# A change to a kernel

A Trainium2 kernel in Tile for eight cores. Each change is traced through the code before it is run; then its result is given, and at the end why.

## The inputs

From the reference program:

~~~python
kernel_name = 'mk_sandwich_d1_jaxref_r8_c21502'
~~~

The reference program's inputs, by name, type and shape, before any split over the cores:

~~~text
L0_attn_hidden_states: bfloat16 [2, 512, 512]
L0_attn_Wq: bfloat16 [512, 4096]
L0_attn_bq: bfloat16 [4096]
L0_attn_Wk: bfloat16 [512, 4096]
L0_attn_bk: bfloat16 [4096]
L0_attn_Wv: bfloat16 [512, 4096]
L0_attn_bv: bfloat16 [4096]
L0_attn_Wo: bfloat16 [4096, 512]
L0_attn_bo: bfloat16 [512]
L0_attn_gq: bfloat16 [4096]
L0_attn_gk: bfloat16 [4096]
L0_ffn_W_base: bfloat16 [512, 512]
L0_ffn_b_base: bfloat16 [512]
L0_ffn_W_gate: bfloat16 [8, 512]
L0_ffn_W_thr: bfloat16 [1, 512]
L0_ffn_b_thr: bfloat16 [1]
L0_ffn_A: bfloat16 [8, 16, 512]
L0_ffn_B: bfloat16 [8, 512, 16]
~~~

## The kernel

This version passes the check below. Lines that stand in the diff are not repeated here, as marked.

~~~python
import concourse.bass as bass
from concourse import mybir
from concourse.masks import make_identity
AF = mybir.ActivationFunctionType
ALU = mybir.AluOpType
AX = mybir.AxisListType
# ... lines 7 to 12 stand in the diff
        "L0_attn_Wq": (None, ALL8),
        "L0_attn_Wk": (None, ALL8),
        "L0_attn_Wv": (None, ALL8),
        "L0_attn_bq": (ALL8,),
        "L0_attn_bk": (ALL8,),
        "L0_attn_bv": (ALL8,),
        "L0_attn_gq": (ALL8,),
        "L0_attn_gk": (ALL8,),
    }
def kernel(tc, ins, outs):
    nc = tc.nc
    out = outs[0]
    x = ins["L0_attn_hidden_states"]
    W = {n: ins["L0_attn_W" + n] for n in "qkvo"}
    B, T, D, H = 2, 512, 512, 4
    SC = 128.0 ** -0.5
# ... lines 29 to 43 stand in the diff
        wbl = cp.tile([128, 4, 512], BF, name="wbl")
        al = cp.tile([128, 512], BF, name="al")
        gl = cp.tile([9, 512], BF, name="gl")
        bl = cp.tile([128, 4, 8, 16], BF, name="bl")
        bthr = cp.tile([128, 1], BF, name="bthr")
        def wload(t, w):
# ... lines 50 to 259 stand in the diff
        x1 = cp.tile([128, D], F32, name="x1")
        nc.vector.tensor_add(x1[:], yn[:], xown[:])
# ... lines 262 to 277 stand in the diff
        nc.vector.reduce_max(out=gm[:], in_=ph[:, 128:136], axis=AX.X)
        nc.vector.tensor_scalar_mul(gm[:], gm[:], -1.0)
        ge = cp.tile([128, 8], F32, name="ge")
        gs = cp.tile([128, 1], F32, name="gs")
        th = cp.tile([128, 1], F32, name="th")
        nc.scalar.activation(out=th[:], in_=ph[:, 136:137], func=AF.Tanh, scale=0.5, bias=bth[:, 0:1])
        nc.scalar.activation(out=ge[:], in_=ph[:, 128:136], func=AF.Exp, bias=gm[:, 0:1], scale=1.0, accum_out=gs[:])
        nc.vector.tensor_scalar(out=th[:], in0=th[:], scalar1=1.0, scalar2=0.0625, op0=ALU.add, op1=ALU.mult)
        nc.vector.reciprocal(out=gs[:], in_=gs[:])
        wg = cp.tile([128, 8], F32, name="wg")
        nc.vector.tensor_scalar(out=wg[:], in0=ge[:], scalar1=gs[:, 0:1], scalar2=th[:, 0:1], op0=ALU.mult, op1=ALU.subtract)
        nc.vector.tensor_scalar_max(wg[:], wg[:], 0.0)
        ws = cp.tile([128, 1], F32, name="ws")
        nc.vector.reduce_sum(out=ws[:], in_=wg[:], axis=AX.X)
        wz = cp.tile([128, 1], F32, name="wz")
        nc.vector.tensor_scalar(out=wz[:], in0=ws[:], scalar1=0.0, scalar2=None, op0=ALU.is_equal)
        nc.vector.tensor_add(ws[:], ws[:], wz[:])
        nc.vector.reciprocal(out=ws[:], in_=ws[:])
        nc.vector.tensor_scalar(out=wg[:], in0=wg[:], scalar1=ws[:, 0:1], scalar2=2.0, op0=ALU.mult, op1=ALU.mult)
# ... lines 297 to 303 stand in the diff
        nc.tensor.matmul(pb[:], hwT[:], bT[:], start=False, stop=True)
        mv, rs = layernorm_stats(pb[:], "f")
        fn = cp.tile([128, D], BF, name="fn")
        nc.vector.tensor_scalar(out=fn[:], in0=pb[:], scalar1=mv[:, 0:1], scalar2=rs[:, 0:1], op0=ALU.subtract, op1=ALU.mult)
        x2 = cp.tile([128, D], BF, name="x2")
        nc.vector.tensor_add(x2[:], fn[:], x1[:])
        og = cp.tile([128, 8, D], BF, name="og")
        with tc.collective(replica_groups=GROUPS, shared_outs=[og[:]], sems=1) as cc:
            (r,) = cc.sems
            i = cc.remote_dma_broadcast_einops(og[:], x2[:], remote_sem=r, repeat="R p f -> S p R f")
# ... lines 314 to 316 stand in the diff
~~~

## The check

Each version is built for the chip and then run in the instruction-level simulator with its race detector on. The run must end, and the outputs must be finite and agree with the reference within bounds. A version can fail by a data race, a semaphore race, a deadlock, NaN or inf, wrong values, a read of memory that it has not written, or a refusal by the build. The simulator fills memory that was never written with NaN and refuses most reads of bytes that still belong to an earlier tile. Tile gives a tile its slot at its first write; tiles of one tag take their slots in the order in which the code first writes them, while other ready work may be reordered; a deadlock over slots is found when the kernel is built.

## Change 1, to the kernel above

~~~diff
--- before.py
+++ after.py
@@ -7,6 +7,7 @@
 BF = mybir.dt.bfloat16
 F32 = mybir.dt.float32
 ALL8 = ("core_a", "core_b", "hbm")
+SAFE = 64.0
 GROUPS = [list(range(8))]
 def input_shard_spec():
     return {
@@ -29,15 +30,13 @@
     with (
         tc.sbuf_pool(name="const", bufs=1) as cp,
         tc.sbuf_pool(name="work", bufs=3) as wp,
-        tc.psum_pool(name="psum", bufs=1) as pp,
     ):
         xt = [cp.tile([128, 4, D], BF, name=f"xt{b}") for b in range(B)]
         wq = cp.tile([128, 4, 512], BF, name="wq")
         wk = cp.tile([128, 4, 512], BF, name="wk")
         wv = cp.tile([128, 4, 512], BF, name="wv")
         wo = cp.tile([128, 32, 512], BF, name="wo")
-        prm = cp.tile([16, 128], BF, name="prm")
-        bvr = cp.tile([1, 512], BF, name="bvr")
+        prm = cp.tile([20, 128], BF, name="prm")
         bor = cp.tile([1, 512], BF, name="bor")
         bbr = cp.tile([1, 512], BF, name="bbr")
         xown = cp.tile([128, D], BF, name="xown")
@@ -50,210 +49,309 @@
             nc.sync.dma_start(out=t[:], in_=w[:, :].rearrange("(c p) n -> p c n", p=128))
         for c in range(4):
             nc.sync.dma_start(out=xt[0][:, c, :], in_=x[0, c * 128:(c + 1) * 128, :])
-        for i, n in enumerate(("bq", "bk", "gq", "gk")):
+        wload(wq, W["q"])
+        for i, n in enumerate(("bq", "bk", "gq", "gk", "bv")):
             nc.sync.dma_start(out=prm[4 * i:4 * i + 4, :], in_=ins["L0_attn_" + n][:].rearrange("(h d) -> h d", h=4))
-        wload(wq, W["q"])
         wload(wk, W["k"])
         nc.sync.dma_start(out=xt[1][:], in_=x[1].rearrange("(c p) d -> p c d", p=128))
         wload(wv, W["v"])
-        nc.sync.dma_start(out=bvr[:], in_=ins["L0_attn_bv"][:].unsqueeze(0))
-        nc.sync.dma_start(out=bor[:], in_=ins["L0_attn_bo"][:].unsqueeze(0))
-        nc.sync.dma_start(out=bbr[:], in_=ins["L0_ffn_b_base"][:].unsqueeze(0))
         pid = nc.sync.partition_id()
-        for b in range(B):
-            nc.sync.dma_start(out=xown[64 * b:64 * b + 64, :], in_=x[b, bass.ds(pid * 64, 64), :])
-        nc.sync.dma_start(out=wbl[:], in_=ins["L0_ffn_W_base"][:, :].rearrange("(c p) d -> p c d", p=128))
-        nc.sync.dma_start(out=al[:], in_=ins["L0_ffn_A"][:, :, :].rearrange("e r d -> (e r) d"))
-        nc.sync.dma_start(out=gl[0:8, :], in_=ins["L0_ffn_W_gate"][:, :])
-        nc.sync.dma_start(out=gl[8:9, :], in_=ins["L0_ffn_W_thr"][:, :])
-        nc.sync.dma_start(out=bthr[:], in_=ins["L0_ffn_b_thr"][:].unsqueeze(0).broadcast_to([128, 1]))
-        wo_v = W["o"][:, :].rearrange("(c p) n -> p c n", p=128)
-        for g in range(4):
-            nc.sync.dma_start(out=wo[:, 8 * g:8 * g + 8, :], in_=wo_v[:, 8 * g:8 * g + 8, :])
-        for oc in range(4):
-            nc.sync.dma_start(out=bl[:, oc], in_=ins["L0_ffn_B"][:, oc * 128:(oc + 1) * 128, :].rearrange("e o r -> o e r"))
+        late = []
         ident = cp.tile([128, 128], BF, name="ident")
         make_identity(nc, ident[:])
-        ones = cp.tile([128, 128], BF, name="ones")
+        ones = cp.tile([128, 512], BF, name="ones")
         nc.vector.memset(ones[:], 1.0)
         nhalf = cp.tile([128, 8], F32, name="nhalf")
         nc.vector.memset(nhalf[:], -0.5)
-        pv = pp.tile([128, 16], BF, name="pprm", tag="t", bufs=2)
-        nc.tensor.transpose(pv[:], prm[:], ident[0:16, 0:16])
-        par = cp.tile([128, 16], F32, name="par")
-        nc.vector.tensor_copy(out=par[:], in_=pv[:])
-        gqk = cp.tile([128, 4], F32, name="gqk")
-        nc.vector.tensor_mul(gqk[:], par[:, 8:12], par[:, 12:16])
-        def layernorm_stats(src, name, rows=128):
+        def layernorm_stats(src, name):
             st = wp.tile([128, 6], F32, name="st_" + name, tag="st")
-            mv = wp.tile([128, 2], F32, name="mv_" + name, tag="mv")
-            rs = wp.tile([128, 1], F32, name="rs_" + name, tag="rs")
-            ve = wp.tile([128, 1], F32, name="ve_" + name, tag="ve")
+            mv = wp.tile([128, 2], F32, name="mv_" + name, tag="mv", bufs=6)
+            rs = wp.tile([128, 1], F32, name="rs_" + name, tag="rs", bufs=6)
             nc.vector.bn_stats(out=st[:], in_=src)
             nc.vector.bn_aggr(out=mv[:], in_=st[:])
-            nc.vector.tensor_scalar_add(ve[:], mv[:, 1:2], 1e-5)
-            nc.gpsimd.tensor_tensor(out=rs[:], in0=ve[:], in1=nhalf[:, 0:1], op=ALU.pow)
+            nc.gpsimd.scalar_tensor_tensor(out=rs[:], in0=mv[:, 1:2], scalar=1e-5, in1=nhalf[:, 0:1], op0=ALU.add, op1=ALU.pow)
             return mv, rs
         xnT = [cp.tile([128, 4, T], BF, name=f"xnT{b}") for b in range(B)]
-        def ln_in(b):
-            for c in range(4):
-                mv, rs = layernorm_stats(xt[b][:, c, :], "x")
-                xn = wp.tile([128, D], BF, name="xn")
-                nc.vector.tensor_scalar(out=xn[:], in0=xt[b][:, c, :], scalar1=mv[:, 0:1], scalar2=rs[:, 0:1],
-                                        op0=ALU.subtract, op1=ALU.mult)
-                pt = pp.tile([128, 4, 128], BF, name="pxT", tag="t", bufs=2)
-                for k in range(4):
-                    nc.tensor.transpose(pt[:, k, :], xn[:, k * 128:(k + 1) * 128], ident[:])
-                nc.scalar.copy(out=xnT[b][:, :, c * 128:(c + 1) * 128], in_=pt[:])
-        qT = [[None] * H for _ in range(B)]
-        kT = [[None] * H for _ in range(B)]
-        vv = [None] * B
-        rq = [None] * B
-        rk = [None] * B
-        bvb = cp.tile([128, 512], BF, name="bvb")
-        def proj_qk(b):
-            ss = pp.tile([128, 8], F32, name="ss", tag="y", bufs=1)
-            for w, wt, dst in ((0, wq, qT), (1, wk, kT)):
+        qT = [[cp.tile([128, 512], BF, name=f"q{b}{h}") for h in range(H)] for b in range(B)]
+        kT = [[cp.tile([128, 512], BF, name=f"k{b}{h}") for h in range(H)] for b in range(B)]
+        qS = [[cp.tile([128, 512], BF, name=f"qs{b}{h}") for h in range(H)] for b in range(B)]
+        vv = [cp.tile([128, 4, H, 129], BF, name=f"v{b}") for b in range(B)]
+        rr = [cp.tile([128, 8], F32, name=f"rr{b}") for b in range(B)]
+        rks = [cp.tile([128, 4], F32, name=f"rks{b}") for b in range(B)]
+        cnt = [cp.tile([128, 1], F32, name=f"cnt{b}") for b in range(B)]
+        par = cp.tile([128, 20], F32, name="par")
+        gqk = cp.tile([128, 4], F32, name="gqk")
+        gsq = cp.tile([128, 8, 2], BF, name="gsq")
+        flag = cp.tile([1, 1], mybir.dt.int32, name="flag")
+        for b in range(B):
+            nc.vector.memset(vv[b][:, :, :, 128:129], 1.0)
+        nc.vector.memset(gsq[:], 1.0)
+        with tc.psum_pool(name="ps1", bufs=1) as pp:
+            pw = pp.tile([128, 512], F32, name="pwarm", tag="ss", bufs=1)
+            for i in range(9):
+                nc.tensor.matmul(pw[:], ones[:, 0:128], ones[:], start=True, stop=True)
+            def ln_in(b):
+                mvs = []
+                for c in range(4):
+                    mvs.append(layernorm_stats(xt[b][:, c, :], "x"))
+                for c in range(4):
+                    mv, rs = mvs[c]
+                    xn = wp.tile([128, D], BF, name="xn")
+                    if b == 0:
+                        nc.vector.tensor_scalar(out=xn[:], in0=xt[b][:, c, :], scalar1=mv[:, 0:1], scalar2=rs[:, 0:1],
+                                                op0=ALU.subtract, op1=ALU.mult)
+                    else:
+                        nm = wp.tile([128, 1], F32, name="nmr", tag="nmr")
+                        nc.gpsimd.scalar_tensor_tensor(out=nm[:], in0=mv[:, 0:1], scalar=-1.0, in1=rs[:], op0=ALU.mult, op1=ALU.mult)
+                        nc.gpsimd.tensor_scalar(out=xn[:], in0=xt[b][:, c, :], scalar1=rs[:, 0:1], scalar2=nm[:, 0:1],
+                                                op0=ALU.mult, op1=ALU.add)
+                    pt = pp.tile([128, 4, 128], BF, name="pxT", tag="t", bufs=2)
+                    for k in range(4):
+                        nc.tensor.transpose(pt[:, k, :], xn[:, k * 128:(k + 1) * 128], ident[:])
+                    nc.scalar.copy(out=xnT[b][:, :, c * 128:(c + 1) * 128], in_=pt[:])
+            def params():
+                pv = pp.tile([128, 20], BF, name="pprm", tag="t", bufs=2)
+                nc.tensor.transpose(pv[:], prm[:], ident[0:20, 0:20])
+                nc.vector.tensor_copy(out=par[:], in_=pv[:])
+                nc.vector.tensor_mul(gqk[:], par[:, 8:12], par[:, 12:16])
+                nc.vector.tensor_mul(gsq[:, :, 1], par[:, 8:16], par[:, 8:16])
+            pend_ss = []
+            def flush_ss(keep):
+                while len(pend_ss) > keep:
+                    pend_ss.pop(0)()
+            def proj_qk(b):
+                ss = pp.tile([128, 2, 4, H, 2], F32, name="ss", tag="ss", bufs=1)
+                for w, wt in ((0, wq), (1, wk)):
+                    for h in range(H):
+                        ps = pp.tile([128, 512], F32, name="pproj", tag="s", bufs=4)
+                        for k in range(4):
+                            nc.tensor.matmul(ps[:], wt[:, k, h * 128:(h + 1) * 128], xnT[b][:, k, :], start=(k == 0), stop=(k == 3))
+                        t = (qT, kT)[w][b][h]
+                        if w == 0:
+                            nc.vector.tensor_scalar_add(t[:], ps[:], par[:, h:h + 1])
+                        else:
+                            nc.scalar.activation(out=t[:], in_=ps[:], func=AF.Identity, bias=par[:, 4 + h:5 + h], scale=1.0)
+                        sq = wp.tile([128, 512], BF, name="sq", bufs=4)
+                        if w == 0:
+                            nc.scalar.activation(out=sq[:], in_=t[:], func=AF.Square)
+                        else:
+                            nc.vector.tensor_mul(sq[:], t[:], t[:])
+                        def ssmm(w=w, h=h, sq=sq):
+                            for c in range(4):
+                                nc.tensor.matmul(ss[:, w, c, h, :], sq[:, c * 128:(c + 1) * 128], gsq[:, 4 * w + h, :],
+                                                 start=True, stop=True)
+                        pend_ss.append(ssmm)
+                        flush_ss(2)
+                def finish():
+                    sm = cp.tile([128, 8], F32, name=f"sm{b}")
+                    nc.vector.reduce_sum(out=sm[:], in_=ss[:, :, :, :, 0].rearrange("p w c h -> p (w c) h"), axis=AX.X)
+                    nw = cp.tile([128, 8], F32, name=f"nw{b}")
+                    nc.vector.reduce_max(out=nw[:], in_=ss[:, :, :, :, 1].rearrange("p w c h -> p (w c) h"), axis=AX.X)
+                    sg = cp.tile([128, 8, 8], F32, name=f"sg{b}")
+                    with tc.collective(replica_groups=GROUPS, shared_outs=[sg[:]], sems=1) as cc:
+                        (r,) = cc.sems
+                        i = cc.remote_dma_broadcast_einops(sg[:], sm[:], remote_sem=r, repeat="R p f -> S p R f")
+                        cc.wait_inc(r, i, acquire=[sg[:]])
+                    tot = cp.tile([128, 8], F32, name=f"tot{b}")
+                    red = nc.vector.reduce_sum(out=tot[:], in_=sg[:].rearrange("p r f -> p f r"), axis=AX.X)
+                    nc.vector.tensor_scalar(out=tot[:], in0=tot[:], scalar1=1.0 / 4096.0, scalar2=1e-6, op0=ALU.mult, op1=ALU.add)
+                    nc.gpsimd.tensor_tensor(out=rr[b][:], in0=tot[:], in1=nhalf[:], op=ALU.pow)
+                    bd = cp.tile([128, 8], F32, name=f"bd{b}")
+                    nc.gpsimd.tensor_tensor(out=bd[:], in0=nw[:], in1=rr[b][:], op=ALU.mult)
+                    nc.gpsimd.tensor_tensor(out=bd[:], in0=bd[:], in1=rr[b][:], op=ALU.mult)
+                    okc = cp.tile([128, 8], BF, name=f"okc{b}")
+                    nc.gpsimd.tensor_scalar(out=okc[:], in0=bd[:], scalar1=SAFE / SC, scalar2=None, op0=ALU.is_le)
+                    nc.gpsimd.tensor_scalar(out=rks[b][:], in0=rr[b][:, 4:8], scalar1=SC, scalar2=1.0, op0=ALU.mult, op1=ALU.mult)
+                    return okc, red
+                return finish
+            def scale_q(b, okc):
+                pk = pp.tile([128, 8], F32, name="pok", tag="m", bufs=1)
+                nc.tensor.matmul(pk[:], ones[:, 0:128], okc[:], start=True, stop=True)
+                nc.vector.reduce_sum(out=cnt[b][:], in_=pk[:], axis=AX.X)
+                rqe = cp.tile([128, 4], F32, name=f"rqe{b}")
+                nc.vector.scalar_tensor_tensor(out=rqe[:], in0=cnt[b][:].broadcast_to([128, 4]), scalar=1023.5, in1=rr[b][:, 0:4],
+                                               op0=ALU.is_ge, op1=ALU.mult)
+                hl = cp.tile([128, 2, 4], BF, name=f"hl{b}")
+                nc.vector.tensor_copy(out=hl[:, 0, :], in_=rqe[:])
+                nc.vector.tensor_sub(hl[:, 1, :], rqe[:], hl[:, 0, :])
+                pb = pp.tile([128, 512], F32, name="pbc", tag="m", bufs=1)
+                for c in range(4):
+                    for j in range(2):
+                        nc.tensor.matmul(pb[:, c * 128:(c + 1) * 128], hl[:, j, c:c + 1].broadcast_to([128, 128]), ident[:],
+                                         start=(j == 0), stop=(j == 1))
                 for h in range(H):
-                    ps = pp.tile([128, 512], F32, name="pproj", tag="s", bufs=3)
-                    for k in range(4):
-                        nc.tensor.matmul(ps[:], wt[:, k, h * 128:(h + 1) * 128], xnT[b][:, k, :],
-                                         start=(k == 0), stop=(k == 3))
-                    sq = wp.tile([128, 512], BF, name="sq")
-                    nc.scalar.activation(out=sq[:], in_=ps[:], func=AF.Square, bias=par[:, 4 * w + h:4 * w + h + 1], scale=1.0)
-                    t = cp.tile([128, 512], BF, name=f"qk{w}{b}{h}")
-                    if w == 0:
-                        nc.vector.tensor_scalar(out=t[:], in0=ps[:], scalar1=par[:, h:h + 1], scalar2=gqk[:, h:h + 1],
-                                                op0=ALU.add, op1=ALU.mult)
-                    else:
-                        nc.vector.tensor_scalar_add(t[:], ps[:], par[:, 4 + h:5 + h])
-                    dst[b][h] = t
-                    for c in range(4):
-                        nc.tensor.matmul(ss[:, 4 * w + c:4 * w + c + 1], sq[:, c * 128:(c + 1) * 128], ones[:, 0:1],
-                                         start=(w == 0 and h == 0 and c == 0), stop=(w == 1 and h == H - 1 and c == 3))
-            sm = cp.tile([128, 8], F32, name=f"sm{b}")
-            nc.vector.tensor_copy(out=sm[:], in_=ss[:])
-            sg = cp.tile([128, 8, 8], F32, name=f"sg{b}")
-            with tc.collective(replica_groups=GROUPS, shared_outs=[sg[:]], sems=1) as cc:
-                (r,) = cc.sems
-                i = cc.remote_dma_broadcast_einops(sg[:], sm[:], remote_sem=r, repeat="R p f -> S p R f")
-                cc.wait_inc(r, i, acquire=[sg[:]])
-            tot = cp.tile([128, 8], F32, name=f"tot{b}")
-            nc.vector.reduce_sum(out=tot[:], in_=sg[:].rearrange("p r f -> p f r"), axis=AX.X)
-            nc.vector.tensor_scalar(out=tot[:], in0=tot[:], scalar1=1.0 / 4096.0, scalar2=1e-6, op0=ALU.mult, op1=ALU.add)
-            rr = cp.tile([128, 8], F32, name=f"rr{b}")
-            nc.gpsimd.tensor_tensor(out=rr[:], in0=tot[:], in1=nhalf[:], op=ALU.pow)
-            rqt = cp.tile([128, 4], F32, name=f"rqt{b}")
-            nc.vector.tensor_scalar_mul(rqt[:], rr[:, 0:4], SC)
-            rq[b] = rqt
-            rk[b] = rr
-        def scale_k(b):
-            hi = cp.tile([128, 4], BF, name=f"hi{b}")
-            hif = cp.tile([128, 4], F32, name=f"hif{b}")
-            lo = cp.tile([128, 4], F32, name=f"lo{b}")
-            nc.vector.tensor_copy(out=hi[:], in_=rk[b][:, 4:8])
-            nc.vector.tensor_copy(out=hif[:], in_=hi[:])
-            nc.vector.tensor_sub(lo[:], rk[b][:, 4:8], hif[:])
-            dg = cp.tile([128, 2, 512], BF, name=f"dg{b}")
-            for j, s in enumerate((hif, lo)):
-                for c in range(4):
-                    nc.gpsimd.tensor_scalar(out=dg[:, j, c * 128:(c + 1) * 128], in0=ident[:], scalar1=s[:, c:c + 1],
-                                            scalar2=1.0, op0=ALU.mult, op1=ALU.mult)
-            pb = pp.tile([128, 512], F32, name="prk", tag="s", bufs=3)
-            for j in range(2):
-                nc.tensor.matmul(pb[:], ones[:], dg[:, j, :], start=(j == 0), stop=(j == 1))
-            rkb = cp.tile([128, 512], F32, name=f"rkb{b}")
-            nc.scalar.copy(out=rkb[:], in_=pb[:])
-            for h in range(H):
-                nc.vector.tensor_mul(kT[b][h][:], kT[b][h][:], rkb[:])
-        def proj_v(b):
-            vt = cp.tile([128, 4, 512], BF, name=f"v{b}")
-            for c in range(4):
-                ps = pp.tile([128, 512], F32, name="pproj", tag="s", bufs=3)
+                    nc.vector.scalar_tensor_tensor(out=qS[b][h][:], in0=qT[b][h][:], scalar=gqk[:, h:h + 1], in1=pb[:],
+                                                   op0=ALU.mult, op1=ALU.mult)
+            def proj_v(b, c):
+                ps = pp.tile([128, 512], F32, name="pproj", tag="s", bufs=4)
                 for k in range(4):
                     nc.tensor.matmul(ps[:], xnT[b][:, k, c * 128:(c + 1) * 128], wv[:, k, :], start=(k == 0), stop=(k == 3))
-                nc.vector.tensor_tensor(out=vt[:, c, :], in0=ps[:], in1=bvb[:], op=ALU.add)
-            vv[b] = vt
-        ln_in(0)
-        ps = pp.tile([128, 512], F32, name="pproj", tag="s", bufs=3)
-        nc.tensor.matmul(ps[:], ones[0:1, :], bvr[:], start=True, stop=True)
-        nc.vector.tensor_copy(out=bvb[:], in_=ps[:])
-        proj_qk(0)
-        ln_in(1)
-        proj_qk(1)
-        proj_v(0)
-        scale_k(0)
-        proj_v(1)
-        scale_k(1)
-        snd = [cp.tile([128, 8, 128], BF, name=f"snd{h}") for h in range(H)]
-        rcv = [cp.tile([128, 8, 128], BF, name=f"rcv{h}") for h in range(H)]
+                nc.scalar.copy(out=vv[b][:, c, :, 0:128], in_=ps[:].rearrange("p (h d) -> p h d", h=H))
+            ln_in(0)
+            params()
+            fin0 = proj_qk(0)
+            ln_in(1)
+            flush_ss(0)
+            okc0, red0 = fin0()
+            fin1 = proj_qk(1)
+            proj_v(0, 0)
+            flush_ss(0)
+            okc1, red1 = fin1()
+            for c in range(1, 4):
+                proj_v(0, c)
+            scale_q(0, okc0)
+            for c in range(4):
+                proj_v(1, c)
+            scale_q(1, okc1)
+            okl = cp.tile([128, 1], F32, name="okl")
+            nc.gpsimd.tensor_tensor(out=okl[:], in0=cnt[0][:], in1=cnt[1][:], op=ALU.add)
+            oka = cp.tile([128, 8, 1], F32, name="oka")
+            with tc.collective(replica_groups=GROUPS, shared_outs=[oka[:]], sems=1) as cc:
+                (r,) = cc.sems
+                i = cc.remote_dma_broadcast_einops(oka[:], okl[:], remote_sem=r, repeat="R p f -> S p R f")
+                cc.wait_inc(r, i, acquire=[oka[:]])
+            oks = cp.tile([1, 1], F32, name="oks")
+            nc.vector.reduce_sum(out=oks[:], in_=oka[0:1, :, 0], axis=AX.X)
+            nc.vector.tensor_scalar(out=flag[:], in0=oks[:], scalar1=8 * 2048 - 0.5, scalar2=None, op0=ALU.is_lt)
+        def delayed(dma):
+            tc.add_manual_dep(dma.ins, red1.ins.name, mybir.DependencyInfo(mybir.DependencyClass.Sync, mybir.DependencyReason.DATA),
+                              reason="keep the queues free for the exchange")
+        wo_v = W["o"][:, :].rearrange("(r h p) n -> p h r n", p=128, h=4)
+        wo_t = wo[:].rearrange("p (h r) n -> p h r n", h=4)
+        for h in range(4):
+            for g in range(2):
+                delayed(nc.sync.dma_start(out=wo_t[:, h, 4 * g:4 * g + 4], in_=wo_v[:, h, 4 * g:4 * g + 4]))
+            if h == 0:
+                for b in range(B):
+                    delayed(nc.sync.dma_start(out=xown[64 * b:64 * b + 64, :], in_=x[b, bass.ds(pid * 64, 64), :]))
+                delayed(nc.sync.dma_start(out=bor[:], in_=ins["L0_attn_bo"][:].unsqueeze(0)))
+        delayed(nc.sync.dma_start(out=wbl[:], in_=ins["L0_ffn_W_base"][:, :].rearrange("(c p) d -> p c d", p=128)))
+        delayed(nc.sync.dma_start(out=al[:], in_=ins["L0_ffn_A"][:, :, :].rearrange("e r d -> (e r) d")))
+        delayed(nc.sync.dma_start(out=gl[0:8, :], in_=ins["L0_ffn_W_gate"][:, :]))
+        delayed(nc.sync.dma_start(out=gl[8:9, :], in_=ins["L0_ffn_W_thr"][:, :]))
+        delayed(nc.sync.dma_start(out=bthr[:], in_=ins["L0_ffn_b_thr"][:].unsqueeze(0).broadcast_to([128, 1])))
+        delayed(nc.sync.dma_start(out=bbr[:], in_=ins["L0_ffn_b_base"][:].unsqueeze(0)))
+        for oc in range(4):
+            delayed(nc.sync.dma_start(out=bl[:, oc], in_=ins["L0_ffn_B"][:, oc * 128:(oc + 1) * 128, :].rearrange("e o r -> o e r")))
+        ctx2 = tc.psum_pool(name="ps2", bufs=1, reuse_waits="tile")
+        pp = ctx2.__enter__()
+        snd = [[cp.tile([128, 8, 64], BF, name=f"snd{h}{b}") for b in range(B)] for h in range(H)]
+        rcv = [cp.tile([128, 8, 2, 64], BF, name=f"rcv{h}") for h in range(H)]
         py = pp.tile([128, 512], F32, name="py", tag="y", bufs=1)
-        nc.tensor.matmul(py[:], ones[0:1, :], bor[:], start=True, stop=False)
-        def attn(b, h):
-            pT = wp.tile([128, 4, 512], BF, name="pT", tag="pT", bufs=2)
-            pr = wp.tile([128, 4, 512], BF, name="pr", tag="pr", bufs=2)
-            mx = wp.tile([128, 4], F32, name="mx", tag="mx")
-            nm = wp.tile([128, 4], F32, name="nm", tag="nm")
-            sm = wp.tile([128, 4], F32, name="sm", tag="sm")
-            ri = wp.tile([128, 4], F32, name="ri", tag="ri")
-            dg = wp.tile([128, 4, 128], BF, name="dgq", tag="dgq", bufs=2)
-            for c in range(4):
-                ps = pp.tile([128, 512], F32, name="pscore", tag="s", bufs=3)
-                nc.tensor.matmul(ps[:], qT[b][h][:, c * 128:(c + 1) * 128], kT[b][h][:], start=True, stop=True)
-                nc.vector.reduce_max(out=mx[:, c:c + 1], in_=ps[:], axis=AX.X)
-                nc.vector.scalar_tensor_tensor(out=nm[:, c:c + 1], in0=mx[:, c:c + 1], scalar=-1.0, in1=rq[b][:, c:c + 1],
-                                               op0=ALU.mult, op1=ALU.mult)
-                nc.scalar.activation(out=pr[:, c, :], in_=ps[:], func=AF.Exp, scale=rq[b][:, c:c + 1],
-                                     bias=nm[:, c:c + 1], accum_out=sm[:, c:c + 1])
-                nc.vector.reciprocal(out=ri[:, c:c + 1], in_=sm[:, c:c + 1])
-                nc.gpsimd.tensor_scalar(out=dg[:, c, :], in0=ident[:], scalar1=ri[:, c:c + 1],
-                                        scalar2=1.0, op0=ALU.mult, op1=ALU.mult)
+        def scores(b, h):
+            pT = wp.tile([128, 4, 512], BF, name="pT", tag="pT", bufs=3)
             for kc in range(4):
-                pt = pp.tile([128, 4, 128], F32, name="ppT", tag="t", bufs=2)
+                ps = pp.tile([128, 512], F32, name="pscore", tag="s", bufs=4)
+                nc.tensor.matmul(ps[:], kT[b][h][:, kc * 128:(kc + 1) * 128], qS[b][h][:], start=True, stop=True)
+                nc.scalar.activation(out=pT[:, kc, :], in_=ps[:], func=AF.Exp, scale=rks[b][:, kc:kc + 1])
+            return pT
+        def pvs(b, h, pT):
+            on = wp.tile([128, 4, 128], BF, name="on", tag="on", bufs=2)
+            for g in range(2):
+                po = pp.tile([128, 2, 256], F32, name="po", tag="o", bufs=2)
+                for j in range(2):
+                    qc = 2 * g + j
+                    for kc in range(4):
+                        nc.tensor.matmul(po[:, j, 0:129], pT[:, kc, qc * 128:(qc + 1) * 128], vv[b][:, kc, h, :],
+                                         start=(kc == 0), stop=(kc == 3))
+                ri = wp.tile([128, 2], F32, name="ri", tag="ri")
+                nc.vector.reciprocal(out=ri[:], in_=po[:, :, 128])
+                nc.vector.tensor_tensor(out=on[:, 2 * g:2 * g + 2, :], in0=po[:, :, 0:128],
+                                        in1=ri[:].unsqueeze(2).broadcast_to([128, 2, 128]), op=ALU.mult)
+            return on
+        def flip(b, h, on):
+            pt = pp.tile([128, 512], BF, name="poT", tag="t", bufs=1)
+            for qc in range(4):
+                nc.tensor.transpose(pt[:, qc * 128:(qc + 1) * 128], on[:, qc, :], ident[:])
+            nc.vector.tensor_scalar_add(snd[h][b][:], pt[:].rearrange("d (s t) -> d s t", s=8), par[:, 16 + h:17 + h])
+        def exchange(b, h):
+            dst = rcv[h][:, :, b, :]
+            with tc.collective(replica_groups=GROUPS, shared_outs=[dst], sems=1) as cc:
+                (r,) = cc.sems
+                i = cc.remote_dma_broadcast_einops(dst, snd[h][b][:], remote_sem=r, rearrange="R p S f -> S p R f")
+                cc.wait_inc(r, i, acquire=[dst])
+        def wo_mm(h, half):
+            for r in range(4 * half, 4 * half + 4):
+                nc.tensor.matmul(py[:], rcv[h][:, r].rearrange("d b t -> d (b t)"), wo[:, h * 8 + r, :],
+                                 start=False, stop=(h == H - 1 and r == 7))
+        units = [(b, h) for h in range(H) for b in range(B)]
+        pT = scores(*units[0])
+        nc.tensor.matmul(py[:], ones[0:1, 0:128], bor[:], start=True, stop=False)
+        for n, (b, h) in enumerate(units):
+            nxt = scores(*units[n + 1]) if n + 1 < len(units) else None
+            on = pvs(b, h, pT)
+            if n >= 3:
+                wo_mm((n - 3) // 2, (n - 3) % 2)
+            flip(b, h, on)
+            exchange(b, h)
+            pT = nxt
+        wo_mm(2, 1)
+        def fallback():
+            for b in range(B):
+                hl = wp.tile([128, 2, 4], BF, name="fhl", tag="fhl", bufs=1)
+                nc.vector.tensor_copy(out=hl[:, 0, :], in_=rr[b][:, 4:8])
+                nc.vector.tensor_sub(hl[:, 1, :], rr[b][:, 4:8], hl[:, 0, :])
+                pb = pp.tile([128, 512], F32, name="fpb", tag="o", bufs=2)
                 for c in range(4):
-                    nc.tensor.matmul(pt[:, c, :], pr[:, c, kc * 128:(kc + 1) * 128], dg[:, c, :], start=True, stop=True)
-                if kc % 2 == 0:
-                    nc.scalar.copy(out=pT[:, kc, :], in_=pt[:])
-                else:
-                    nc.vector.tensor_copy(out=pT[:, kc, :], in_=pt[:])
-            po = pp.tile([128, 512], F32, name="po", tag="o", bufs=2)
-            for kc in range(4):
-                nc.tensor.matmul(po[:], vv[b][:, kc, h * 128:(h + 1) * 128], pT[:, kc, :], start=(kc == 0), stop=(kc == 3))
-            nc.vector.tensor_copy(out=snd[h][:, :, b * 64:(b + 1) * 64], in_=po[:].rearrange("p (s t) -> p s t", s=8))
-        def exchange(h):
-            with tc.collective(replica_groups=GROUPS, shared_outs=[rcv[h][:]], sems=1) as cc:
-                (r,) = cc.sems
-                i = cc.remote_dma_broadcast_einops(rcv[h][:], snd[h][:], remote_sem=r, rearrange="R p S f -> S p R f")
-                cc.wait_inc(r, i, acquire=[rcv[h][:]])
-        def wo_mm(h):
-            for r in range(8):
-                nc.tensor.matmul(py[:], rcv[h][:, r, :], wo[:, r * 4 + h, :], start=False, stop=(h == H - 1 and r == 7))
-        for h in range(H):
-            attn(0, h)
-            attn(1, h)
-            exchange(h)
-            if h > 0:
-                wo_mm(h - 1)
+                    for j in range(2):
+                        nc.tensor.matmul(pb[:, c * 128:(c + 1) * 128], hl[:, j, c:c + 1].broadcast_to([128, 128]), ident[:],
+                                         start=(j == 0), stop=(j == 1))
+                for h in range(H):
+                    nc.vector.tensor_tensor(out=kT[b][h][:], in0=kT[b][h][:], in1=pb[:], op=ALU.mult)
+                    nc.vector.tensor_scalar_mul(qS[b][h][:], qT[b][h][:], gqk[:, h:h + 1])
+                rqs = wp.tile([128, 4], F32, name="frq", tag="frq", bufs=1)
+                nc.vector.tensor_scalar_mul(rqs[:], rr[b][:, 0:4], SC)
+                for h in range(H):
+                    pTf = wp.tile([128, 4, 512], BF, name="pT", tag="pT", bufs=3)
+                    sums = wp.tile([128, 4], F32, name="fsum", tag="fsum", bufs=1)
+                    for c in range(4):
+                        ps = pp.tile([128, 512], F32, name="pscore", tag="s", bufs=4)
+                        nc.tensor.matmul(ps[:], qS[b][h][:, c * 128:(c + 1) * 128], kT[b][h][:], start=True, stop=True)
+                        nm = wp.tile([128, 1], F32, name="fnm", tag="fnm")
+                        nc.vector.reduce_max(out=nm[:], in_=ps[:], axis=AX.X)
+                        nc.vector.scalar_tensor_tensor(out=nm[:], in0=nm[:], scalar=-1.0, in1=rqs[:, c:c + 1], op0=ALU.mult, op1=ALU.mult)
+                        pr = wp.tile([128, 512], BF, name="fpr", tag="fpr", bufs=2)
+                        nc.scalar.activation(out=pr[:], in_=ps[:], func=AF.Exp, scale=rqs[:, c:c + 1], bias=nm[:, 0:1],
+                                             accum_out=sums[:, c:c + 1])
+                        nc.vector.reciprocal(out=sums[:, c:c + 1], in_=sums[:, c:c + 1])
+                        nc.vector.tensor_scalar_mul(pr[:], pr[:], sums[:, c:c + 1])
+                        pt = pp.tile([128, 4, 128], BF, name="fpt", tag="t", bufs=1)
+                        for kc in range(4):
+                            nc.tensor.transpose(pt[:, kc, :], pr[:, kc * 128:(kc + 1) * 128], ident[:])
+                        nc.vector.tensor_copy(out=pTf[:, :, c * 128:(c + 1) * 128], in_=pt[:])
+                    po = pp.tile([128, 512], F32, name="fpo", tag="o", bufs=2)
+                    for kc in range(4):
+                        nc.tensor.matmul(po[:], vv[b][:, kc, h, 0:128], pTf[:, kc, :], start=(kc == 0), stop=(kc == 3))
+                    nc.vector.tensor_scalar_add(snd[h][b][:], po[:].rearrange("d (s t) -> d s t", s=8), par[:, 16 + h:17 + h])
+                    exchange(b, h)
+            nc.tensor.matmul(py[:], ones[0:1, 0:128], bor[:], start=True, stop=False)
+            for h in range(H):
+                wo_mm(h, 0)
+                wo_mm(h, 1)
         wbT = cp.tile([128, 4, 512], BF, name="wbT")
         agT = cp.tile([128, 4, 137], BF, name="agT")
         bT = cp.tile([128, 512], BF, name="bT")
         for k in range(4):
-            pt = pp.tile([128, 512], BF, name="pw", tag="t", bufs=2)
+            pt = pp.tile([128, 512], BF, name="pw", tag="t", bufs=1)
             for oc in range(4):
                 nc.tensor.transpose(pt[:, oc * 128:(oc + 1) * 128], wbl[:, oc, k * 128:(k + 1) * 128], ident[:])
             nc.scalar.copy(out=wbT[:, k, :], in_=pt[:])
         for k in range(4):
-            pt = pp.tile([128, 144], BF, name="pw", tag="t", bufs=2)
+            pt = pp.tile([128, 144], BF, name="pw", tag="t", bufs=1)
             nc.tensor.transpose(pt[:, 0:128], al[:, k * 128:(k + 1) * 128], ident[:])
             nc.tensor.transpose(pt[:, 128:137], gl[:, k * 128:(k + 1) * 128], ident[0:9, 0:9])
             nc.scalar.copy(out=agT[:, k, :], in_=pt[:, 0:137])
-        pt = pp.tile([128, 512], BF, name="pw", tag="t", bufs=2)
+        pt = pp.tile([128, 512], BF, name="pw", tag="t", bufs=1)
         for oc in range(4):
             nc.tensor.transpose(pt[:, oc * 128:(oc + 1) * 128], bl[:, oc].rearrange("p e r -> p (e r)"), ident[:])
         nc.scalar.copy(out=bT[:], in_=pt[:])
         bth = cp.tile([128, 1], F32, name="bth")
         nc.vector.tensor_scalar_mul(bth[:], bthr[:], 0.5)
-        wo_mm(H - 1)
+        wo_mm(3, 0)
+        wo_mm(3, 1)
+        fl = nc.values_load(flag[0:1, 0:1], min_val=0, max_val=1)
+        with tc.If(fl != 0):
+            fallback()
         mv, rs = layernorm_stats(py[:], "y")
         yn = cp.tile([128, D], BF, name="yn")
         nc.vector.tensor_scalar(out=yn[:], in0=py[:], scalar1=mv[:, 0:1], scalar2=rs[:, 0:1], op0=ALU.subtract, op1=ALU.mult)
@@ -262,16 +360,16 @@
         mv, rs = layernorm_stats(x1[:], "x1")
         xn2 = cp.tile([128, D], BF, name="xn2")
         nc.vector.tensor_scalar(out=xn2[:], in0=x1[:], scalar1=mv[:, 0:1], scalar2=rs[:, 0:1], op0=ALU.subtract, op1=ALU.mult)
-        pt = pp.tile([128, 4, 128], BF, name="pxT", tag="t", bufs=2)
+        pt = pp.tile([128, 4, 128], BF, name="pxT", tag="t", bufs=1)
         for k in range(4):
             nc.tensor.transpose(pt[:, k, :], xn2[:, k * 128:(k + 1) * 128], ident[:])
         xn2T = cp.tile([128, 4, 128], BF, name="xn2T")
         nc.vector.tensor_copy(out=xn2T[:], in_=pt[:])
-        ph = pp.tile([128, 137], F32, name="ph", tag="s", bufs=3)
+        ph = pp.tile([128, 137], F32, name="ph", tag="s", bufs=4)
         for k in range(4):
             nc.tensor.matmul(ph[:], xn2T[:, k, :], agT[:, k, :], start=(k == 0), stop=(k == 3))
         pb = pp.tile([128, 512], F32, name="pbase", tag="o", bufs=2)
-        nc.tensor.matmul(pb[:], ones[0:1, :], bbr[:], start=True, stop=False)
+        nc.tensor.matmul(pb[:], ones[0:1, 0:128], bbr[:], start=True, stop=False)
         for k in range(4):
             nc.tensor.matmul(pb[:], xn2T[:, k, :], wbT[:, k, :], start=False, stop=False)
         gm = cp.tile([128, 1], F32, name="gm")
@@ -297,7 +395,7 @@
         hw = cp.tile([128, 8, 16], BF, name="hw")
         nc.vector.tensor_tensor(out=hw[:], in0=ph[:, 0:128].rearrange("p (e r) -> p e r", e=8),
                                 in1=wg[:].unsqueeze(2).broadcast_to([128, 8, 16]), op=ALU.mult)
-        pt = pp.tile([128, 128], BF, name="pxT", tag="t", bufs=2)
+        pt = pp.tile([128, 128], BF, name="pxT", tag="t", bufs=1)
         nc.tensor.transpose(pt[:], hw[:].rearrange("p e r -> p (e r)"), ident[:])
         hwT = cp.tile([128, 128], BF, name="hwT")
         nc.vector.tensor_copy(out=hwT[:], in_=pt[:])
@@ -314,3 +412,4 @@
             cc.wait_inc(r, i, acquire=[og[:]])
         for b in range(B):
             nc.sync.dma_start(out=out[b].rearrange("(r t) d -> t r d", r=8), in_=og[64 * b:64 * b + 64])
+        ctx2.__exit__(None, None, None)
~~~

### Trace

1. The hunks in order.
   - Constant `SAFE`. The single PSUM pool is replaced by `ps1`, closed after the projections, and `ps2`, opened by `__enter__` and closed on the last line.
   - `prm` grows to 20 rows to take `bv`; `bvr` and `bvb` go. `ones` widens to 512.
   - Late weights go behind `delayed`, and `wo` is stored head-major.
   - `layernorm_stats` fuses add and pow on GpSimd. `ln_in(1)` normalises on GpSimd.
   - `ss` becomes `[128,2,4,H,2]`, filled by queued `ssmm` calls. `scale_q` replaces `scale_k`. `vv` gains a column of ones.
   - A collective `oka` and an int32 `flag` are added.
   - Attention computes transposed scores. `snd` and the exchange are split per (h, b). `fallback` sits in `tc.If`.
   - Tail tags become `t` bufs 1 and `s` bufs 4.

2. PSUM banks. `ps1`: `ss` 1, `t` 2, `s` 4, `m` 1, total 8. `ps2`: `y` 1, `s` 4, `o` 2, `t` 1, total 8. Tiles `[128,512]` F32 are 2048 bytes, and `po` `[128,2,256]` F32 is 2048 bytes as well. Both pools fit exactly. Accesses to `ps2` over old `ps1` banks are Tile's to order; `reuse_waits="tile"` names the granularity.

3. Parameters. Five DMAs write prm rows 0..19, then `transpose(pv[:], prm[:], ident[0:20, 0:20])` gives 20 columns: bq 0–3, bk 4–7, gq 8–11, gk 12–15, bv 16–19. `par[:, 16 + h:17 + h]` is therefore bv of head h with d on the partition. `params()` runs before `proj_qk(0)`. `gsq` is set to 1 whole, then column 1 becomes g squared, so column 0 sums squares and column 1 weights them. All are written before they are read.

4. Can the queue over `sq` deadlock? `sq` has 4 slots. In the first trips closures pile up to 3 before `flush_ss(2)` runs the oldest, so at the fourth `sq` two are pending and one has been consumed. At h=3 of w=1 two remain; for b=0 they are flushed after `ln_in(1)`, before `fin0()`. For b=1, `proj_v(0, 0)` comes between, using only `s`, and then `flush_ss(0)`. The `ss` tag has one slot: `pw` is never read, ss0 is read by both reductions in `fin0()`, and ss1's first matmul is issued after that. No cycle over slots appears.

5. Accumulation bits in `ss`. Each matmul writes two columns with `start=True, stop=True`. The Trainium skill's PSUM page says that the flag clears bits over the whole bank, not data, and an interrupted group would lose its sum. Here no column is added to twice, so clearing does no harm. In `pbc`, the pair j=0,1 finishes before the next c starts. In `po`, the four kc of j=0 finish before j=1 clears. In `py`, one start is followed only by `start=False`, with the bank to itself.

6. Statistics tags. `ln_in` makes four `mv`/`rs` pairs before using any; those tags have 6 slots, so four live fit. `st` has 3 and is released by `bn_aggr`. For b=1, xn = x*rs + (-mean*rs), the same value. GpSimd operands here (`xt`, `mv`, `rs`, `nhalf`, `cnt`, `nw`, `rr`) are in SBUF; `pk`, `pb` and `po` are read by VectorE. The VectorE instructions that pair a PSUM input with an SBUF one in `scale_q` (`pb`) and `pvs` (`po`) take one input from PSUM each. Whether GpSimd takes `scalar_tensor_tensor` with pow the Trainium skill does not say; it is left as a small risk.

7. Scale arithmetic. `sm` columns are 4w+c, so `rr[:, 0:4]` is q and 4:8 is k. The matmul with `hl[:, j, c:c+1].broadcast_to` against `ident` gives out[m,n] = hl[n], which spreads rq along the free axis on every partition, in high and low bf16 parts. `qS = qT * gqk * rq`. Scores put keys on partitions, with `scale=rks[b][:, kc:kc + 1]` = rk·SC. This matches the old product.

8. Without a maximum, can exp overflow? `okc` tests bd ≤ 64/SC, where bd is a squared weighted norm, for q and k alike. The product of norms is then at most 64/SC and the scaled score at most 64; exp(64) is about 6e27, finite in fp32 and bf16. Otherwise `cnt` < 1023.5 and `is_ge` zeroes qS, so the main path gives exp(0)=1. No inf.

9. The flag. Each core has `cnt` 1024 per b, 2048 in `okl`, and 16384 over eight. Threshold 16383.5 gives 0 when all are safe. Every core sums the same eight values, so all take the same branch, and collectives inside `tc.If` match across cores. `flag` is written before `values_load`.

10. Values and exchange. `vv` columns 0–127 come from ScalarE copies for c=0..3, column 128 from memset; `po[:, :, 128]` is the sum of weights. Since normalised weights sum to 1, adding bv after `flip` equals adding it to v. `snd[h][b]` `[128,8,64]` splits 512 tokens by receiver. It lands in `rcv[h][:, :, b, :]`; the two b halves are disjoint 64-element runs, each with its own semaphore and `wait_inc(..., acquire=[dst])`.

11. `wo` order. Source rows are r·512 + h·128 + p, stored at `h*8+r`, and `wo_mm` reads `wo[:, h * 8 + r, :]`. Unit n=3 runs (0,0), n=5 (1,0), n=7 (2,0), then (2,1), (3,0), (3,1): 32 matmuls, stop on the last. At n=3, `rcv[0]` was exchanged at n=0 and n=1. `rcv[3]` is filled at n=6 and n=7, before its use.

12. Delayed loads. They depend on `red1`, a reduction that needs only `sg1`, which comes from projections whose loads are not delayed. `wo`, `xown`, `bor` and the rest are written in program order before their readers, so no cycle arises and Tile tracks their reads.

13. Slots in attention. `pT` has 3 and at most two are live (pT and nxt). `po` has two, `on` two, and `t` one, freed by the copy to `snd`. Fallback reuses `s`, `o`, `t`, `pT` after their last reads, and restarts `py` with `start=True` after the earlier group has ended. If not taken, `py` keeps the first result.

14. Forecast. No fault was found. The riskiest new access is the strided remote write to `rcv`, closed by its own semaphore and `acquire=[dst]`; what remains is builder acceptance of the GpSimd form and of collectives in `tc.If`. A pass is expected.

Verdict before the run: it passes the check (chance of passing: 77 in 100).

### Result

The version was refused by the build.

~~~text
ValueError: I-198: Engine Pool is invalid for TensorScalarPtr instruction. Must be DVE. A scalar_tensor_tensor runs only on the Vector engine (DVE), and the compiler refuses the program. Use nc.vector.scalar_tensor_tensor
~~~

## Trying a fix

The build refuses a `scalar_tensor_tensor` issued on Pool, which it lowers to TensorScalarPtr and allows only on DVE. Step 6 left this form open as a risk without settling it. The change brought two such calls: `layernorm_stats` fuses the add of 1e-5 and the pow, and `ln_in(1)` computes `nm` from `mv` and `rs`. The message names no line, but the helper is traced first, for `ln_in(0)`; mending it alone would leave the `nm` call. The repair must supply both values through forms that their engines take. The first is split again, with `tensor_scalar_add` on VectorE into `ve` and `tensor_tensor` pow on GpSimd, as in the passing version. The second moves to VectorE, where attention used the same two multiplications. The other printed `scalar_tensor_tensor` calls are already `nc.vector`.

~~~diff
--- before.py
+++ after.py
@@ -70,5 +70,7 @@
             nc.vector.bn_stats(out=st[:], in_=src)
             nc.vector.bn_aggr(out=mv[:], in_=st[:])
-            nc.gpsimd.scalar_tensor_tensor(out=rs[:], in0=mv[:, 1:2], scalar=1e-5, in1=nhalf[:, 0:1], op0=ALU.add, op1=ALU.pow)
+            ve = wp.tile([128, 1], F32, name="ve_" + name, tag="ve")
+            nc.vector.tensor_scalar_add(ve[:], mv[:, 1:2], 1e-5)
+            nc.gpsimd.tensor_tensor(out=rs[:], in0=ve[:], in1=nhalf[:, 0:1], op=ALU.pow)
             return mv, rs
         xnT = [cp.tile([128, 4, T], BF, name=f"xnT{b}") for b in range(B)]
@@ -103,5 +105,5 @@
                     else:
                         nm = wp.tile([128, 1], F32, name="nmr", tag="nmr")
-                        nc.gpsimd.scalar_tensor_tensor(out=nm[:], in0=mv[:, 0:1], scalar=-1.0, in1=rs[:], op0=ALU.mult, op1=ALU.mult)
+                        nc.vector.scalar_tensor_tensor(out=nm[:], in0=mv[:, 0:1], scalar=-1.0, in1=rs[:], op0=ALU.mult, op1=ALU.mult)
                         nc.gpsimd.tensor_scalar(out=xn[:], in0=xt[b][:, c, :], scalar1=rs[:, 0:1], scalar2=nm[:, 0:1],
                                                 op0=ALU.mult, op1=ALU.add)
~~~

No `scalar_tensor_tensor` remains on Pool, and both values keep their arithmetic. `ve` adds three four-byte slots per partition before padding, each freed by its pow, so four pending statistics cannot block. Tile orders the new crossings between engines. The refusal came early in the build, so it could hide another in the remaining GpSimd forms, the manual dependencies or the collectives inside `tc.If`. That hidden risk outweighs the risk of the two edits. Chance of passing: 72 in 100.

The patched version passed the check.

The run confirms that no other call was refused and that the patched version passes every part of the check; it was not run on a chip. The patch cures the fault for the check. It gives up the fused add and pow in `layernorm_stats`, whose add returns to VectorE, and moves the `nm` product from GpSimd to VectorE. The two edits were run together, so neither is proven alone. No third such call is printed.

## Why change 1 failed

The deciding rule comes from the message: a `scalar_tensor_tensor` is accepted on the Vector engine only, whatever its ALU operations and wherever its operands lie. Before the change, the add of 1e-5 was a VectorE instruction, GpSimd's pow was a `tensor_tensor`, and attention's `scalar_tensor_tensor` was `nc.vector`. Those choices kept the form off GpSimd.

On a chip. The build refuses this version, so no program exists and nothing reaches a chip.

The trace in hindsight. Step 6 went wrong. It checked that the GpSimd operands lie in SBUF and named the right instruction and engine, but it tied the doubt to pow, left it as "a small risk", and passed over the second call, which uses only `ALU.mult`. The printed code gave a hint: in the removed lines the one `scalar_tensor_tensor` was `nc.vector`, while GpSimd computed only with `tensor_tensor` and `tensor_scalar`. Two calls of an operation on an engine that had not issued it in the printed code deserved more weight. Step 14 was wrong to find no fault and to expect a pass while acceptance of the GpSimd form was still open.

Step 5 says that in `py` one start is followed only by `start=False`. That holds for the main path; `fallback` issues a second start, as step 13 notes. Step 10 says "each with its own semaphore", but the code shows `sems=1` per collective, and nothing printed shows that the eight are distinct. The patched version passed, so the check found no further fault in what it built and ran.

To carry over. When a change moves an operation to an engine on which the old kernel never issued it, check that instruction on that engine, apart from its operands' memory and its ALU operations; `scalar_tensor_tensor` is accepted only on the Vector engine.
